# A change to a kernel

A Trainium2 kernel in raw Bass. Each change is traced through the code before it is run; then its result is given, and at the end why.

## The inputs

From the reference program:

~~~python
kernel_name = 'mk_adj_resnorm_d2_adj_r2_a4bab5'
_drawn_inputs = setup_inputs
def setup_inputs(seed: int=0):
    np.random.seed(seed)
    _w = jnp.asarray
    def _rec_inputs():
        import jax
        import jax.numpy as jnp
        _gk = jax.random.key(seed)
        x = -0.001003 + 1 * jax.random.normal(jax.random.fold_in(_gk, 1), (6144, 128), jnp.float32)
        _w = (1.0 + jnp.arange(6144, dtype=jnp.float32)) ** (-0.5)
        _w = _w / _w.mean()
        _pij = jnp.clip(0.000651042 * _w[:, None] * _w[None, :], 0.0, 1.0)
        _a = jax.random.uniform(jax.random.fold_in(_gk, 2), (6144, 6144)) < _pij
        adj = _a.astype(jnp.int32)
        return (x, adj)
    x, adj = _rec_inputs()
    def _L0_gnn_setup():
        import jax, jax.numpy as jnp
        import numpy as np
        M = 6144
        N = 6144
        D = 128
        TEMPERATURE = 0.07
        NEG_PAD = jnp.float32(-2 ** 32 + 1)
        key = jax.random.key(seed)
        k1, k2, k3, k4 = jax.random.split(key, 4)
        xx_anchor = jax.random.normal(k1, (M, D), dtype=jnp.float32)
        inp = jax.random.normal(k2, (N, D), dtype=jnp.float32)
        adj = (jax.random.uniform(k3, (M, N)) < 0.002).astype(jnp.int32)
        limit = jnp.sqrt(6.0 / (D + D)).astype(jnp.float32)
        weight = jax.random.uniform(k4, (D, D), minval=-limit, maxval=limit, dtype=jnp.float32)
        return {'xx_anchor': xx_anchor, 'input': inp, 'adj': adj, 'weight': weight}
    _L0_gnn_all = _L0_gnn_setup()
    _L0_gnn_in = {k: v for k, v in _L0_gnn_all.items() if k in ('input', 'weight')}
    del _L0_gnn_all
    def _L1_gnn_setup():
        import jax, jax.numpy as jnp
        import numpy as np
        N = 4096
        IN_F = 128
        OUT_F = 128
        ALPHA = 0.2
        NEG_INF = -9000000000000000.0
        key = jax.random.key(seed)
        k1, k2, k3, k4, k5 = jax.random.split(key, 5)
        mole_out = jax.random.normal(k1, (N, IN_F), dtype=jnp.float32)
        adj = jax.random.randint(k2, (N, N), 0, 2, dtype=jnp.int32)
        W = jax.random.normal(k3, (IN_F, OUT_F), dtype=jnp.float32) / np.sqrt(IN_F)
        a1 = jax.random.normal(k4, (OUT_F,), dtype=jnp.float32) / np.sqrt(2 * OUT_F)
        a2 = jax.random.normal(k5, (OUT_F,), dtype=jnp.float32) / np.sqrt(2 * OUT_F)
        return {'mole_out': mole_out, 'adj': adj, 'W': W, 'a1': a1, 'a2': a2}
    _L1_gnn_all = _L1_gnn_setup()
    _L1_gnn_in = {k: v for k, v in _L1_gnn_all.items() if k in ('W', 'a1', 'a2')}
    del _L1_gnn_all
    return {'x': x, 'adj': adj, 'L0_gnn_input': _L0_gnn_in['input'], 'L0_gnn_weight': _L0_gnn_in['weight'], 'L1_gnn_W': _L1_gnn_in['W'], 'L1_gnn_a1': _L1_gnn_in['a1'], 'L1_gnn_a2': _L1_gnn_in['a2']}
def setup_inputs(seed=0):
    import zlib
    import numpy as np
    out = dict(_drawn_inputs(seed))
    spreads = {}
    factors = {}
    for name, (base, spread) in spreads.items():
        noise = np.random.default_rng([zlib.crc32(name.encode()), seed]).standard_normal(out[name].shape)
        drawn = base * np.exp(spread * noise) if base else spread * noise
        out[name] = jnp.asarray(drawn.astype(out[name].dtype))
    for name, factor in factors.items():
        out[name] = (out[name] * factor).astype(out[name].dtype)
    return out
~~~

## The kernel

This version passes the check below. Parts that the changes do not touch are left out, as marked.

~~~python
import math
from contextlib import ExitStack
import concourse.bass as bass
from concourse import mybir
P = 128
CHUNK = 512
QUARTERS = 4
LAG = 3
PT_SLOTS = 4
PV_LAG = 2
PARTS = 8
PART_SLOTS = 4
Z_LEAD = 2
GW = 1024
P_SLOTS = 5
HI_SLOTS = 4
LO_SLOTS = 3
LO_LAG = 2
SPLITS = 26
TEMPERATURE = 0.07
SLOPE = 0.2
EPS = 1e-5
SPLIT_SCALE = 64.0
MASK_BIG = 2.0 ** 60
PROB_SHIFT = 14 * math.log(2.0)
ALU = mybir.AluOpType
ACT = mybir.ActivationFunctionType
AX_X = mybir.AxisListType.X
F32, F16, BF16, F32R = mybir.dt.float32, mybir.dt.float16, mybir.dt.bfloat16, mybir.dt.float32r
I32, U8, U16 = mybir.dt.int32, mybir.dt.uint8, mybir.dt.uint16
RMAX = bass.bass_isa.ReduceOp.max
def build(nc, x, adj, inp, w0, w1, a1, a2, edge_rows, out):
    N, D = x.shape
    NB = N // P
    C = N // CHUNK
    QW = N // QUARTERS
    QC = C // QUARTERS
    PB = NB // PARTS
    BPC = CHUNK // P
    NSB = 4
    NPT = 2
    PAIRS = C // 2
    NG = N // GW
    GT = GW // P
    UB = PB // 2
    assert D == P and N == 12 * CHUNK and N % GW == 0
    EXP_SCALE = 1.0 / (TEMPERATURE * SPLIT_SCALE * SPLIT_SCALE)
    with ExitStack() as ctx:
        first = ctx.enter_context(ExitStack())
        def sb(name, shape, dt):
            return ctx.enter_context(nc.sbuf_tensor(name, shape, dt))
        def sem(name):
            return ctx.enter_context(nc.semaphore(name))
        ident = sb("ident", [P, P], F32)
        averager = sb("averager", [P, P], F32)
        w1_sb = sb("w1_sb", [P, P], F32)
        w1_c = sb("w1_c", [P, P + 1], F32)
# ... lines 58 to 61 left out
        x1_all = sb("x1_all", [P, NB, P], F32)
# ... lines 63 to 65 left out
        consts = sb("consts", [P, GT], F32)
        s_top = sb("s_top", [P, 2], F32)
        def sb0(name, shape, dt):
            return first.enter_context(nc.sbuf_tensor(name, shape, dt))
# ... lines 70 to 98 left out
        p1_hi = sb("p1_hi", [P, HI_SLOTS, GW], F32R)
        p1_lo = sb("p1_lo", [P, LO_SLOTS, GW], F32R)
        accT = sb("accT", [P, GW], F32)
        u_w, h_w, ex_w, m_w = (sb(name, [P, GT, P], F32) for name in ("u_w", "h_w", "ex_w", "m_w"))
        y_w = sb("y_w", [P, 2, GT, P], F32)
        mean_rep = sb("mean_rep", [P, P], F32)
        mean_wh = sb("mean_wh", [P, P], F32)
        empty, den, inv = (sb(name, [P, GT], F32) for name in ("empty", "den", "inv"))
        stats8 = sb("stats8", [P, GT, 6], F32)
        moments8 = sb("moments8", [P, GT, 2], F32)
        ve8, rstd8, nbias8 = (sb(name, [P, GT], F32) for name in ("ve8", "rstd8", "nbias8"))
        ps = ctx.enter_context(nc.psum_tensor("ps", [P, 8, CHUNK], F32))
        SCORE0, PT0, PV, MISC = 0, NSB, NSB + NPT, NSB + NPT + 1
        w0_sb, w0T, w1T = (x1_all[:, i, :] for i in range(3))
        def scores_bank(c):
            return ps[:, SCORE0 + c % NSB, :]
# ... lines 115 to 118 left out
        def pairs_of(q):
            return ((q + 1) * QC + 1) // 2
        def row_chunk(par, c):
            return rows[:, par * N + c * CHUNK:par * N + (c + 1) * CHUNK]
        ACC0, R_ROW, OUT3, SPARE = 0, 4, 6, 7
        def split_of(n):
            return (n * SPLITS) % NB < SPLITS
        def splits_before(n):
            return sum(split_of(m) for m in range(n))
        def plains_before(n):
            return n - splits_before(n)
        def acc_half(par, i):
            return ps[:, ACC0 + 2 * par + i, :]
        def out_tile(par, k):
            bank = (ACC0 + 2 * par, ACC0 + 2 * par + 1, OUT3)[k // 3]
            return ps[:, bank, k % 3 * (P + 1):(k % 3 + 1) * (P + 1)]
        def out_dens(par):
            six = ps[:, ACC0 + 2 * par:ACC0 + 2 * par + 2, 0:3 * (P + 1)].rearrange("p b (k d) -> p b k d", d=P + 1)
            two = ps[:, OUT3, 0:2 * (P + 1)].rearrange("p (k d) -> p k d", d=P + 1)
            return six[:, :, :, P:P + 1], two[:, :, P:P + 1]
        def as_six(t):
            return t[:, 0:6].rearrange("p (b k a) -> p b k a", b=2, a=1)
        def as_two(t):
            return t[:, 6:8].rearrange("p (k a) -> p k a", a=1)
        def pair_rows(of, t):
            return of.rearrange("(u p h) d -> u h p d", p=P, h=2)[t // 2, t % 2]
        weights_in = sem("weights_in")
# ... lines 146 to 174 left out
        edges_set, edges_out = sem("edges_set"), [sem(f"edges_out{q}") for q in range(QUARTERS)]
        edgesT_in = [sem(f"edgesT_in{i}") for i in range(PART_SLOTS)]
        s_prod_set, s_set, total_set = sem("s_prod_set"), sem("s_set"), sem("total_set")
        s_part, s_all = sem("s_part"), sem("s_all")
        s1_clamped, s2_shifted = sem("s1_clamped"), sem("s2_shifted")
        r_set, e_set, d_set, r_ready = sem("r_set"), sem("e_set"), sem("d_set"), sem("r_ready")
        vals1_set, vals1_hi_set, vals1_lo_set = sem("vals1_set"), sem("vals1_hi_set"), sem("vals1_lo_set")
# ... lines 182 to 184 left out
        hi_set, hi_used, lo_set, lo_used = sem("hi_set"), sem("hi_used"), sem("lo_set"), sem("lo_used")
        accT_set, out_done = sem("accT_set"), sem("out_done")
        empty_set, den_set, inv1_set = sem("empty_set"), sem("den_set"), sem("inv1_set")
        u1w_set, h_set, hneg_set, ex_set, m_set = (
            sem("u1w_set"), sem("h_set"), sem("hneg_set"), sem("ex_set"), sem("m_set"))
        v1_set, v_set, stats8_set, moments8_set = sem("v1_set"), sem("v_set"), sem("stats8_set"), sem("moments8_set")
        ve8_set, rstd8_set, nbias_set, y_set = sem("ve8_set"), sem("rstd8_set"), sem("nbias_set"), sem("y_set")
        y_out = [sem(f"y_out{i}") for i in range(2)]
        def after(eng, s, count):
            if not isinstance(count, int) or count > 0:
                eng.wait_ge(s, count)
# ... lines 196 to 201 left out
        def tiles(eng, body):
            for t in range(NB + 2):
                body(t, t % 2, t)
# ... lines 205 to 215 left out
        def _(sp):
            inp_rows = inp.rearrange("(b p) d -> p b d", p=P)
            sp.dma_start(w0_sb, w0).then_inc(weights_in, 16)
            sp.dma_start(w1_sb[:], w1).then_inc(weights_in, 16)
            sp.dma_start(a21[:, 1:2], a1.rearrange("(d a) -> d a", a=1)).then_inc(weights_in, 16)
            sp.dma_start(a21[:, 0:1], a2.rearrange("(d a) -> d a", a=1)).then_inc(weights_in, 16)
            for q in range(QUARTERS):
                b = NB // QUARTERS
                dst = rows[:, q * b * P:(q + 1) * b * P].rearrange("p (b d) -> p b d", d=P)
                sp.dma_start(dst, inp_rows[:, q * b:(q + 1) * b, :]).then_inc(inp_in[q], 16)
                if q == 0:
                    sp.dma_start(xq[:], pair_rows(x, 0)).then_inc(xq_in, 16)
                sp.dma_start(adj_sb[:, q, :], pair_rows(adj, 0)[:, q * QW:(q + 1) * QW]).then_inc(adj_in[q], 16)
            def store_edges(t, q):
                sp.wait_ge(edges_set, QUARTERS * t + q + 1)
                sp.dma_start(pair_rows(edge_rows, t)[:, q * QW // 2:(q + 1) * QW // 2], edges[:, q, :]).then_inc(edges_out[q], 16)
            def load_tile(t, par, known):
                if scores_of(known) and known != 0:
                    after(sp, x_turned, t)
                    sp.dma_start(xq[:], pair_rows(x, t)).then_inc(xq_in, 16)
                    for q in range(QUARTERS):
                        after(sp, mask_set, QUARTERS * (t - 1) + q + 1)
                        sp.dma_start(adj_sb[:, q, :], pair_rows(adj, t)[:, q * QW:(q + 1) * QW]).then_inc(adj_in[q], 16)
                        store_edges(t - 1, q)
                if known == NB:
                    for q in range(QUARTERS):
                        store_edges(t - 1, q)
                if known is None or 1 <= known <= NB:
                    after(sp, x1_set, t - 2)
                    sp.dma_start(xr[:, 1 - par, :], pair_rows(x, t - 1)).then_inc(xr_in[1 - par], 16)
            tiles(sp, load_tile)
            for q in range(QUARTERS):
                sp.wait_ge(edges_out[q], 16 * NB)
            sp.wait_ge(masked, PAIRS * NB)
            def move_group(g):
                if g < NG:
                    for i in range(PARTS):
                        after(sp, p1_set, NB * g + (i - PART_SLOTS + 1) * PB)
                        sp.dma_start_transpose(edgesT[:, i % PART_SLOTS],
                                               edge_rows[g * GW:(g + 1) * GW, i * PB * P // 2:(i + 1) * PB * P // 2]
                                               ).then_inc(edgesT_in[i % PART_SLOTS], 16)
                if g > 0:
                    sp.wait_ge(y_set, g)
                    sp.dma_start(out.rearrange("(u p h) d -> p u h d", p=P, h=2)[:, GT // 2 * (g - 1):GT // 2 * g],
                                 y_w[:, (g - 1) % 2].rearrange("p (u h) d -> p u h d", h=2)).then_inc(y_out[(g - 1) % 2], 16)
            for g in range(NG + 1):
                move_group(g)
            for i in range(2):
                sp.wait_ge(y_out[i], 16 * NG // 2)
        @block.gpsimd
        def _(pool):
            nc.gpsimd.memset(ident[:], 0.0).then_inc(const_set, 1)
            nc.gpsimd.memset(consts[:], -0.5).then_inc(const_set, 1)
            nc.gpsimd.memset(averager[:], 1.0 / P).then_inc(avg_set, 1)
            nc.gpsimd.memset(w1_c[:, P:P + 1], 1.0 / P).then_inc(avg_set, 1)
            pool.wait_ge(const_set, 2)
            nc.gpsimd.affine_select(out=ident[:], in_=ident[:], compare_op=ALU.not_equal, fill=1.0, base=0,
                                    pattern=[[-1, P]], channel_multiplier=1).then_inc(ident_set, 1)
# ... lines 274 to 279 left out
            def make_edges(t, q):
                after(pool, edges_out[q], 16 * t)
                pool.wait_ge(mask_set, QUARTERS * t + q + 1)
                nc.gpsimd.tensor_scalar(edge_bytes[:, q, :], neg_mask[:, q, :], 1.0 / MASK_BIG, 1.0, ALU.mult,
                                        ALU.add).then_inc(edges_set, 1)
# ... lines 285 to 298 left out
            def tile_rstd(t, par, known):
# ... lines 300 to 305 left out
                if ends_tile(known):
                    pool.wait_ge(ve_set, t - 1)
                    nc.gpsimd.tensor_tensor(small[:, 4:5], small[:, 3:4], consts[:, 0:1], ALU.pow).then_inc(rstd_set, 1)
                    score_cols(t - 2)
                if ahead:
                    make_edges(t + 1, 1)
            tiles(pool, tile_rstd)
            pool.wait_ge(s_part, 1)
            nc.gpsimd.partition_all_reduce(s_top[:, 1:2], s_top[:, 0:1], P, RMAX).then_inc(s_all, 1)
            def low_part(g, n):
                k = splits_before(n)
                m = SPLITS * g + k
                if g == 0:
                    pool.wait_ge(vals1_hi_set, k + 1)
                    nc.gpsimd.tensor_tensor(vals1_lo[:, k, :], vals1[:, n, :], vals1_hi[:, k, :].bitcast(F32),
                                            ALU.subtract).then_inc(vals1_lo_set, 1)
                pool.wait_ge(hi_set, m + 1)
                after(pool, lo_used, m + 1 - LO_SLOTS)
                nc.gpsimd.tensor_tensor(p1_lo[:, m % LO_SLOTS, :], p1[:, (NB * g + n) % P_SLOTS, :],
                                        p1_hi[:, m % HI_SLOTS, :].bitcast(F32), ALU.subtract).then_inc(lo_set, 1)
            def sum_up(q):
                pool.wait_ge(m_set, q + 1)
                nc.gpsimd.tensor_tensor(m_w[:], m_w[:], x1_all[:, GT * q:GT * (q + 1), :], ALU.add).then_inc(v1_set, 1)
                pool.wait_ge(ex_set, q + 1)
                pool.wait_ge(v1_set, q + 1)
                nc.gpsimd.tensor_tensor(m_w[:], m_w[:], ex_w[:], ALU.add).then_inc(v_set, 1)
            def rstd_of(q):
                pool.wait_ge(ve8_set, q + 1)
                nc.gpsimd.tensor_tensor(rstd8[:], ve8[:], consts[:], ALU.pow).then_inc(rstd8_set, 1)
            for g in range(NG + 1):
                for n in range(NB):
                    if g < NG and split_of(n):
                        low_part(g, n)
                    if g > 0 and n == 17:
                        sum_up(g - 1)
                    if g > 0 and n == 26:
                        rstd_of(g - 1)
        @block.tensor
        def _(pe):
            pe.wait_ge(ident_set, 1)
            pe.wait_ge(weights_in, 64)
            nc.tensor.transpose(ps[:, MISC, 0:P], w0_sb, ident[:])
            nc.tensor.transpose(ps[:, MISC, P:2 * P], w1_sb[:], ident[:]).then_inc(wT_turned, 1)
            pe.wait_ge(wT_copied, 1)
            for k in range(2):
# ... lines 351 to 432 left out
            def spread_r(g):
                for k in range(GT):
                    row = ps[:, R_ROW + k // 4, :].rearrange("p (u d h) -> p u h d", d=P, h=2)[:, k % 4 // 2, k % 2, :]
                    mm = nc.tensor.transpose(row, r_col[:, GT * g + k:GT * g + k + 1].to_broadcast([P, P]), ident[:])
                mm.then_inc(r_ready, 1)
            def low_products(g, k):
                m = SPLITS * g + k
                pe.wait_ge(lo_set, m + 1)
                for i in range(2):
                    mm = nc.tensor.matmul(acc_half(g % 2, i), vals1_hi[:, k, :],
                                          p1_lo[:, m % LO_SLOTS, i * CHUNK:(i + 1) * CHUNK], start=False,
                                          stop=(k == SPLITS - 1))
                mm.then_inc(lo_used, 1)
            def products(g, n):
                if g == 0:
                    pe.wait_ge(vals1_set, n + 1)
                if split_of(n):
# ... lines 450 to 454 left out
                    for v in (vals1_hi, vals1_lo):
                        for i in range(2):
                            mm = nc.tensor.matmul(acc_half(g % 2, i), v[:, k, :],
                                                  p1_hi[:, m % HI_SLOTS, i * CHUNK:(i + 1) * CHUNK],
                                                  start=(n == 0 and v is vals1_hi), stop=False)
                    mm.then_inc(hi_used, 1)
                else:
                    pe.wait_ge(p1_set, NB * g + n + 1)
                    for i in range(2):
                        mm = nc.tensor.matmul(acc_half(g % 2, i), vals1[:, n, :],
                                              p1[:, (NB * g + n) % P_SLOTS, i * CHUNK:(i + 1) * CHUNK],
                                              start=(n == 0), stop=False)
                    mm.then_inc(p1_used, 1)
            def finish_group(q):
                pe.wait_ge(accT_set, q + 1)
                accT_pairs = accT[:].rearrange("d (u p h) -> d u h p", p=P, h=2)
                for k in range(GT):
                    mm = nc.tensor.matmul(out_tile(q % 2, k), accT_pairs[:, k // 2, k % 2, :], w1_c[:], start=True, stop=True)
                mm.then_inc(out_done, 1)
            def mean_of_wh():
                pe.wait_ge(total_set, NB)
                nc.tensor.matmul(ps[:, SPARE, 0:P], x1_total[:], averager[:], start=True, stop=True).then_inc(mean_turned, 1)
                pe.wait_ge(mean_repd, 1)
                nc.tensor.matmul(ps[:, SPARE, P:2 * P], mean_rep[:], w1_c[:, 0:P], start=True, stop=True).then_inc(mean_made, 1)
            pe.wait_ge(masked, PAIRS * NB)
            pe.wait_ge(r_set, 1)
            spread_r(0)
            for g in range(NG):
                after(pe, u1w_set, g - 1)
                for n in range(NB):
                    if n == NB - 3 and g < NG - 1:
                        pe.wait_ge(p1_set, NB * (g + 1))
# ... lines 487 to 489 left out
                    if split_of(n) and k >= 0:
                        low_products(g, k)
                    if n == 5 and g > 0:
                        finish_group(g - 1)
                    if n == 8 and g == 0:
                        mean_of_wh()
                for k in range(SPLITS - LO_LAG, SPLITS):
                    low_products(g, k)
            finish_group(NG - 1)
        @block.scalar
        def _(act):
            act.wait_ge(wT_turned, 1)
            nc.scalar.copy(w0T, ps[:, MISC, 0:P])
            nc.scalar.copy(w1T, ps[:, MISC, P:2 * P]).then_inc(wT_copied, 1)
            def inpT_out(c):
                act.wait_ge(inp_turned, c + 1)
                nc.scalar.copy(row_chunk(1, c), ps[:, PT0 + c % 2, :]).then_inc(inpT_copied, 1)
            def z_high(c):
# ... lines 508 to 558 left out
            def make_vals1(n):
                nc.scalar.activation(vals1[:, n, :], x1_all[:, n, :], ACT.Identity, scale=d_col[:, n:n + 1],
                                     bias=d_col[:, n:n + 1]).then_inc(vals1_set, 1)
                if split_of(n):
                    act.wait_ge(vals1_set, n + 1)
                    nc.scalar.copy(vals1_hi[:, splits_before(n), :], vals1[:, n, :]).then_inc(vals1_hi_set, 1)
            def high_part(g, n):
                m = SPLITS * g + splits_before(n)
                act.wait_ge(p1_set, NB * g + n + 1)
                after(act, hi_used, m + 1 - HI_SLOTS)
                after(act, lo_set, m + 1 - HI_SLOTS)
                nc.scalar.copy(p1_hi[:, m % HI_SLOTS, :], p1[:, (NB * g + n) % P_SLOTS, :]).then_inc(hi_set, 1)
            def acc_out(q):
                act.wait_ge(lo_used, SPLITS * (q + 1))
                after(act, out_done, q)
                nc.scalar.copy(accT[:], ps[:, ACC0 + 2 * (q % 2):ACC0 + 2 * (q % 2) + 2, :].rearrange("p b w -> p (b w)")
                               ).then_inc(accT_set, 1)
            def elu_parts(q):
                act.wait_ge(u1w_set, q + 1)
                act.wait_ge(inv1_set, q + 1)
                for k in range(GT):
                    op = nc.scalar.activation(h_w[:, k, :], u_w[:, k, :], ACT.Copy, scale=inv[:, k:k + 1])
                op.then_inc(h_set, 1)
                act.wait_ge(h_set, q + 1)
                nc.scalar.activation(ex_w[:], h_w[:], ACT.Relu, scale=-1.0).then_inc(hneg_set, 1)
                nc.scalar.activation(m_w[:], h_w[:], ACT.Relu).then_inc(m_set, 1)
                act.wait_ge(hneg_set, q + 1)
                nc.scalar.activation(ex_w[:], ex_w[:], ACT.Exp, scale=-1.0).then_inc(ex_set, 1)
            def normalize(q):
                act.wait_ge(nbias_set, q + 1)
                if q >= 2:
                    act.wait_ge(y_out[q % 2], 16 * (q // 2))
                for k in range(GT):
                    op = nc.scalar.activation(y_w[:, q % 2, k, :], m_w[:, k, :], ACT.Identity, scale=rstd8[:, k:k + 1],
                                              bias=nbias8[:, k:k + 1])
                op.then_inc(y_set, 1)
            for n in range(4):
                make_vals1(n)
            for g in range(NG + 1):
                for n in range(NB):
# ... lines 599 to 602 left out
                    if g < NG and split_of(n):
                        high_part(g, n)
                    if g > 0 and n == 14:
                        elu_parts(g - 1)
                    if g > 0 and n == 30:
                        normalize(g - 1)
        @block.vector
        def _(dve):
            dve.wait_ge(wa_made, 1)
            nc.vector.tensor_tensor(w1_c[:, 0:P], w1_sb[:], ps[:, PV, 2 * P:3 * P], ALU.subtract).then_inc(w1_centred, 1)
            nc.vector.tensor_copy(wa_rep[:].rearrange("p a d -> p (a d)"), ps[:, PV, 0:2 * P]).then_inc(wa_copied, 1)
            inp_v = rows[:, 0:N].rearrange("p (b d) -> p b d", d=P)
# ... lines 615 to 638 left out
            def tile_steps(t, par, known):
                for c in range(C):
# ... lines 641 to 705 left out
                    if c == C - 1 and scores_of(known):
# ... lines 707 to 710 left out
                        nc.vector.tensor_scalar(exp_bias[:, par:par + 1], row_max[:], -EXP_SCALE, PROB_SHIFT, ALU.mult,
                                                ALU.add).then_inc(bias_set, 1)
            tiles(dve, tile_steps)
            dve.wait_ge(s_set, NB)
            nc.vector.reduce_max(s_top[:, 0:1], s_cols[:, 0, :], AX_X).then_inc(s_part, 1)
            dve.wait_ge(s_all, 1)
            nc.vector.tensor_scalar(shifted[:, 1, :], s_cols[:, 1, :], s_top[:, 1:2], 0.0, ALU.add, ALU.max).then_inc(s1_clamped, 1)
            nc.vector.tensor_scalar(shifted[:, 0, :], s_cols[:, 0, :], s_top[:, 1:2], None, ALU.subtract).then_inc(s2_shifted, 1)
            dve.wait_ge(e_set, 1)
            def weights(g, n):
                part = n // PB
                if n == 0:
                    dve.wait_ge(r_ready, g + 1)
                if n % PB == 0:
                    dve.wait_ge(edgesT_in[part % PART_SLOTS], 16 * (PARTS // PART_SLOTS * g + part // PART_SLOTS + 1))
                old = NB * g + n - P_SLOTS
                if old >= 0:
                    og, on = old // NB, old % NB
                    if split_of(on):
                        dve.wait_ge(lo_set, SPLITS * og + splits_before(on) + 1)
                    else:
                        dve.wait_ge(p1_used, (NB - SPLITS) * og + plains_before(on) + 1)
                nc.vector.scalar_tensor_tensor(out=p1[:, (NB * g + n) % P_SLOTS, :],
                                               in0=ps[:, R_ROW:R_ROW + 2, :].rearrange("p b w -> p (b w)"),
                                               scalar=e_col[:, n:n + 1],
                                               in1=edgesT_bytes[:, part % PART_SLOTS, n % PB // 2, n % 2, :],
                                               op0=ALU.max, op1=ALU.mult).then_inc(p1_set, 1)
            def mean_steps():
                dve.wait_ge(mean_turned, 1)
                nc.vector.tensor_scalar(mean_rep[:], ps[:, SPARE, 0:P], 1.0 / NB, None, ALU.mult).then_inc(mean_repd, 1)
                dve.wait_ge(mean_made, 1)
                nc.vector.tensor_copy(mean_wh[:], ps[:, SPARE, P:2 * P]).then_inc(mean_set, 1)
                dve.wait_ge(mean_set, 1)
            def denominators(q):
                dve.wait_ge(out_done, q + 1)
                for part, of in ((as_six, out_dens(q % 2)[0]), (as_two, out_dens(q % 2)[1])):
                    op = nc.vector.tensor_scalar(part(empty), of, 0.0, None, ALU.is_equal)
                op.then_inc(empty_set, 1)
                dve.wait_ge(empty_set, q + 1)
                for part, of in ((as_six, out_dens(q % 2)[0]), (as_two, out_dens(q % 2)[1])):
                    op = nc.vector.tensor_tensor(part(den), of, part(empty), ALU.add)
                op.then_inc(den_set, 1)
            def numerators(q):
                dve.wait_ge(den_set, q + 1)
                nc.vector.reciprocal(inv[:], den[:]).then_inc(inv1_set, 1)
                for k in range(GT):
                    op = nc.vector.scalar_tensor_tensor(out=u_w[:, k, :], in0=mean_wh[:], scalar=empty[:, k:k + 1],
                                                        in1=out_tile(q % 2, k)[:, 0:P], op0=ALU.mult, op1=ALU.add)
                op.then_inc(u1w_set, 1)
            def statistics(q):
                dve.wait_ge(v_set, q + 1)
                for k in range(GT):
                    op = nc.vector.bn_stats(stats8[:, k, :], m_w[:, k, :])
                op.then_inc(stats8_set, 1)
                dve.wait_ge(stats8_set, q + 1)
                for k in range(GT):
                    op = nc.vector.bn_aggr(moments8[:, k, :], stats8[:, k, :])
                op.then_inc(moments8_set, 1)
                dve.wait_ge(moments8_set, q + 1)
                nc.vector.tensor_scalar(ve8[:].rearrange("p (k a) -> p k a", a=1), moments8[:, :, 1:2], EPS, None,
                                        ALU.add).then_inc(ve8_set, 1)
            def shift_of(q):
                dve.wait_ge(rstd8_set, q + 1)
                nc.vector.scalar_tensor_tensor(out=nbias8[:].rearrange("p (k a) -> p k a", a=1), in0=moments8[:, :, 0:1],
                                               scalar=-1.0, in1=rstd8[:].rearrange("p (k a) -> p k a", a=1),
                                               op0=ALU.mult, op1=ALU.mult).then_inc(nbias_set, 1)
            for g in range(NG + 1):
                for n in range(NB):
                    if g < NG:
                        weights(g, n)
                    if g == 0 and n == 12:
                        mean_steps()
                    if g > 0 and n == 10:
                        denominators(g - 1)
                    if g > 0 and n == 11:
                        numerators(g - 1)
                    if g > 0 and n == 25:
                        statistics(g - 1)
                    if g > 0 and n == 30:
                        shift_of(g - 1)
def kernel(x, adj, L0_gnn_input, L0_gnn_weight, L1_gnn_W, L1_gnn_a1, L1_gnn_a2):
    import numpy as np
    import concourse.bacc as bacc
    from concourse.bass_utils import run_bass_kernel_spmd
    nc = bacc.Bacc("TRN2", target_bir_lowering=False, num_devices=1)
    given = {"x": x, "adj": adj, "inp": L0_gnn_input, "w0": L0_gnn_weight, "w1": L1_gnn_W, "a1": L1_gnn_a1,
             "a2": L1_gnn_a2}
    arrays = {name: np.ascontiguousarray(a) for name, a in given.items()}
    aps = [nc.dram_tensor(name, a.shape, mybir.dt.from_np(a.dtype), kind="ExternalInput").ap()
           for name, a in arrays.items()]
    out = nc.dram_tensor("out", arrays["x"].shape, F32, kind="ExternalOutput").ap()
    edge_rows = nc.dram_tensor("edge_rows", (arrays["adj"].shape[0], arrays["adj"].shape[1] // 2), U16, kind="Internal").ap()
    build(nc, *aps, edge_rows, out)
    result = run_bass_kernel_spmd(nc, [arrays], core_ids=[0])
    return result.results[0]["out"]
~~~

## The check

Each version is built for the chip and then run in the instruction-level simulator with its race detector on. The run must end, and the outputs must be finite and agree with the reference within bounds. A version can fail by a data race, a semaphore race, a deadlock, NaN or inf, wrong values, a read of memory that it has not written, or a refusal by the build. The simulator fills memory that was never written with NaN and refuses most reads of bytes that still belong to an earlier tile.

## Change 1, to the kernel above

~~~diff
--- before.py
+++ after.py
@@ -12,11 +12,11 @@
 PART_SLOTS = 4
 Z_LEAD = 2
 GW = 1024
-P_SLOTS = 5
-HI_SLOTS = 4
-LO_SLOTS = 3
+P_SLOTS = 8
+HI_SLOTS = 5
+LO_SLOTS = 4
 LO_LAG = 2
-SPLITS = 26
+SPLITS = 30
 TEMPERATURE = 0.07
 SLOPE = 0.2
 EPS = 1e-5
@@ -28,7 +28,6 @@
 AX_X = mybir.AxisListType.X
 F32, F16, BF16, F32R = mybir.dt.float32, mybir.dt.float16, mybir.dt.bfloat16, mybir.dt.float32r
 I32, U8, U16 = mybir.dt.int32, mybir.dt.uint8, mybir.dt.uint16
-RMAX = bass.bass_isa.ReduceOp.max
 def build(nc, x, adj, inp, w0, w1, a1, a2, edge_rows, out):
     N, D = x.shape
     NB = N // P
@@ -99,14 +98,14 @@
         p1_hi = sb("p1_hi", [P, HI_SLOTS, GW], F32R)
         p1_lo = sb("p1_lo", [P, LO_SLOTS, GW], F32R)
         accT = sb("accT", [P, GW], F32)
-        u_w, h_w, ex_w, m_w = (sb(name, [P, GT, P], F32) for name in ("u_w", "h_w", "ex_w", "m_w"))
+        u_w, neg_w, v_w = (sb(name, [P, GT, P], F32) for name in ("u_w", "neg_w", "v_w"))
         y_w = sb("y_w", [P, 2, GT, P], F32)
         mean_rep = sb("mean_rep", [P, P], F32)
         mean_wh = sb("mean_wh", [P, P], F32)
         empty, den, inv = (sb(name, [P, GT], F32) for name in ("empty", "den", "inv"))
         stats8 = sb("stats8", [P, GT, 6], F32)
         moments8 = sb("moments8", [P, GT, 2], F32)
-        ve8, rstd8, nbias8 = (sb(name, [P, GT], F32) for name in ("ve8", "rstd8", "nbias8"))
+        ve8, rstd8, scaled8, nbias8 = (sb(name, [P, GT], F32) for name in ("ve8", "rstd8", "scaled8", "nbias8"))
         ps = ctx.enter_context(nc.psum_tensor("ps", [P, 8, CHUNK], F32))
         SCORE0, PT0, PV, MISC = 0, NSB, NSB + NPT, NSB + NPT + 1
         w0_sb, w0T, w1T = (x1_all[:, i, :] for i in range(3))
@@ -120,7 +119,8 @@
             return ((q + 1) * QC + 1) // 2
         def row_chunk(par, c):
             return rows[:, par * N + c * CHUNK:par * N + (c + 1) * CHUNK]
-        ACC0, R_ROW, OUT3, SPARE = 0, 4, 6, 7
+        ACC0, R_ROW, EX0, OUT3 = 0, 4, 6, 7
+        SPARE = EX0
         def split_of(n):
             return (n * SPLITS) % NB < SPLITS
         def splits_before(n):
@@ -129,17 +129,22 @@
             return n - splits_before(n)
         def acc_half(par, i):
             return ps[:, ACC0 + 2 * par + i, :]
-        def out_tile(par, k):
-            bank = (ACC0 + 2 * par, ACC0 + 2 * par + 1, OUT3)[k // 3]
-            return ps[:, bank, k % 3 * (P + 1):(k % 3 + 1) * (P + 1)]
-        def out_dens(par):
-            six = ps[:, ACC0 + 2 * par:ACC0 + 2 * par + 2, 0:3 * (P + 1)].rearrange("p b (k d) -> p b k d", d=P + 1)
-            two = ps[:, OUT3, 0:2 * (P + 1)].rearrange("p (k d) -> p k d", d=P + 1)
-            return six[:, :, :, P:P + 1], two[:, :, P:P + 1]
-        def as_six(t):
-            return t[:, 0:6].rearrange("p (b k a) -> p b k a", b=2, a=1)
-        def as_two(t):
-            return t[:, 6:8].rearrange("p (k a) -> p k a", a=1)
+        def out_place(q, k):
+            par = q % 2
+            if q < NG - 1:
+                return (ACC0 + 2 * par, ACC0 + 2 * par + 1, OUT3)[k // 3], k % 3
+            return (ACC0 + 2 * par + k // 4, k % 4) if k % 4 < 3 else (R_ROW + k // 4, 0)
+        def out_tile(q, k):
+            bank, i = out_place(q, k)
+            return ps[:, bank, i * (P + 1):(i + 1) * (P + 1)]
+        def h_rows(par):
+            return ps[:, ACC0 + 2 * par:ACC0 + 2 * par + 2, :].rearrange("p b (k d) -> p (b k) d", d=P)
+        ex_rows = ps[:, EX0:EX0 + 2, :].rearrange("p b (k d) -> p (b k) d", d=P)
+        units = [(q, 0, GT) for q in range(NG - 1)] + [(NG - 1, 0, GT // 2), (NG - 1, GT // 2, GT)]
+        def units_of(g):
+            return [w for w, unit in enumerate(units) if unit[0] == g]
+        def units_until(g):
+            return sum(unit[0] < g for unit in units)
         def pair_rows(of, t):
             return of.rearrange("(u p h) d -> u h p d", p=P, h=2)[t // 2, t % 2]
         weights_in = sem("weights_in")
@@ -175,7 +180,7 @@
         edges_set, edges_out = sem("edges_set"), [sem(f"edges_out{q}") for q in range(QUARTERS)]
         edgesT_in = [sem(f"edgesT_in{i}") for i in range(PART_SLOTS)]
         s_prod_set, s_set, total_set = sem("s_prod_set"), sem("s_set"), sem("total_set")
-        s_part, s_all = sem("s_part"), sem("s_all")
+        s_part, s_spread, s_all = sem("s_part"), sem("s_spread"), sem("s_all")
         s1_clamped, s2_shifted = sem("s1_clamped"), sem("s2_shifted")
         r_set, e_set, d_set, r_ready = sem("r_set"), sem("e_set"), sem("d_set"), sem("r_ready")
         vals1_set, vals1_hi_set, vals1_lo_set = sem("vals1_set"), sem("vals1_hi_set"), sem("vals1_lo_set")
@@ -185,10 +190,10 @@
         hi_set, hi_used, lo_set, lo_used = sem("hi_set"), sem("hi_used"), sem("lo_set"), sem("lo_used")
         accT_set, out_done = sem("accT_set"), sem("out_done")
         empty_set, den_set, inv1_set = sem("empty_set"), sem("den_set"), sem("inv1_set")
-        u1w_set, h_set, hneg_set, ex_set, m_set = (
-            sem("u1w_set"), sem("h_set"), sem("hneg_set"), sem("ex_set"), sem("m_set"))
+        u1w_set, h_set, hneg_set, ex_set = sem("u1w_set"), sem("h_set"), sem("hneg_set"), sem("ex_set")
         v1_set, v_set, stats8_set, moments8_set = sem("v1_set"), sem("v_set"), sem("stats8_set"), sem("moments8_set")
-        ve8_set, rstd8_set, nbias_set, y_set = sem("ve8_set"), sem("rstd8_set"), sem("nbias_set"), sem("y_set")
+        ve8_set, rstd8_set, scaled8_set, nbias_set = sem("ve8_set"), sem("rstd8_set"), sem("scaled8_set"), sem("nbias_set")
+        y_set, y_rest_set = sem("y_set"), sem("y_rest_set")
         y_out = [sem(f"y_out{i}") for i in range(2)]
         def after(eng, s, count):
             if not isinstance(count, int) or count > 0:
@@ -255,13 +260,16 @@
                                                edge_rows[g * GW:(g + 1) * GW, i * PB * P // 2:(i + 1) * PB * P // 2]
                                                ).then_inc(edgesT_in[i % PART_SLOTS], 16)
                 if g > 0:
-                    sp.wait_ge(y_set, g)
-                    sp.dma_start(out.rearrange("(u p h) d -> p u h d", p=P, h=2)[:, GT // 2 * (g - 1):GT // 2 * g],
-                                 y_w[:, (g - 1) % 2].rearrange("p (u h) d -> p u h d", h=2)).then_inc(y_out[(g - 1) % 2], 16)
+                    for w in units_of(g - 1):
+                        q, lo, hi = units[w]
+                        sp.wait_ge(y_set, w + 1)
+                        after(sp, y_rest_set, w - (NG - 2))
+                        sp.dma_start(out.rearrange("(u p h) d -> p u h d", p=P, h=2)[:, (GT * q + lo) // 2:(GT * q + hi) // 2],
+                                     y_w[:, q % 2, lo:hi].rearrange("p (u h) d -> p u h d", h=2)).then_inc(y_out[q % 2], 16)
             for g in range(NG + 1):
                 move_group(g)
             for i in range(2):
-                sp.wait_ge(y_out[i], 16 * NG // 2)
+                sp.wait_ge(y_out[i], 16 * sum(unit[0] % 2 == i for unit in units))
         @block.gpsimd
         def _(pool):
             nc.gpsimd.memset(ident[:], 0.0).then_inc(const_set, 1)
@@ -310,8 +318,6 @@
                 if ahead:
                     make_edges(t + 1, 1)
             tiles(pool, tile_rstd)
-            pool.wait_ge(s_part, 1)
-            nc.gpsimd.partition_all_reduce(s_top[:, 1:2], s_top[:, 0:1], P, RMAX).then_inc(s_all, 1)
             def low_part(g, n):
                 k = splits_before(n)
                 m = SPLITS * g + k
@@ -323,23 +329,24 @@
                 after(pool, lo_used, m + 1 - LO_SLOTS)
                 nc.gpsimd.tensor_tensor(p1_lo[:, m % LO_SLOTS, :], p1[:, (NB * g + n) % P_SLOTS, :],
                                         p1_hi[:, m % HI_SLOTS, :].bitcast(F32), ALU.subtract).then_inc(lo_set, 1)
-            def sum_up(q):
-                pool.wait_ge(m_set, q + 1)
-                nc.gpsimd.tensor_tensor(m_w[:], m_w[:], x1_all[:, GT * q:GT * (q + 1), :], ALU.add).then_inc(v1_set, 1)
-                pool.wait_ge(ex_set, q + 1)
-                pool.wait_ge(v1_set, q + 1)
-                nc.gpsimd.tensor_tensor(m_w[:], m_w[:], ex_w[:], ALU.add).then_inc(v_set, 1)
-            def rstd_of(q):
-                pool.wait_ge(ve8_set, q + 1)
-                nc.gpsimd.tensor_tensor(rstd8[:], ve8[:], consts[:], ALU.pow).then_inc(rstd8_set, 1)
+            def rstd_of(w):
+                q, lo, hi = units[w]
+                column = slice(lo, hi)
+                pool.wait_ge(moments8_set, w + 1)
+                nc.gpsimd.tensor_scalar(ve8[:, column].rearrange("p (k a) -> p k a", a=1), moments8[:, column, 1:2], EPS, None,
+                                        ALU.add).then_inc(ve8_set, 1)
+                pool.wait_ge(ve8_set, w + 1)
+                nc.gpsimd.tensor_tensor(rstd8[:, column], ve8[:, column], consts[:, column], ALU.pow).then_inc(rstd8_set, 1)
+                pool.wait_ge(rstd8_set, w + 1)
+                nc.gpsimd.tensor_tensor(scaled8[:, column].rearrange("p (k a) -> p k a", a=1), moments8[:, column, 0:1],
+                                        rstd8[:, column].rearrange("p (k a) -> p k a", a=1), ALU.mult).then_inc(scaled8_set, 1)
             for g in range(NG + 1):
                 for n in range(NB):
                     if g < NG and split_of(n):
                         low_part(g, n)
-                    if g > 0 and n == 17:
-                        sum_up(g - 1)
                     if g > 0 and n == 26:
-                        rstd_of(g - 1)
+                        for w in units_of(g - 1):
+                            rstd_of(w)
         @block.tensor
         def _(pe):
             pe.wait_ge(ident_set, 1)
@@ -465,11 +472,13 @@
                                               p1[:, (NB * g + n) % P_SLOTS, i * CHUNK:(i + 1) * CHUNK],
                                               start=(n == 0), stop=False)
                     mm.then_inc(p1_used, 1)
-            def finish_group(q):
+            def finish_unit(w):
+                q, lo, hi = units[w]
                 pe.wait_ge(accT_set, q + 1)
+                after(pe, v_set, w if q < NG - 1 else NG - 1)
                 accT_pairs = accT[:].rearrange("d (u p h) -> d u h p", p=P, h=2)
-                for k in range(GT):
-                    mm = nc.tensor.matmul(out_tile(q % 2, k), accT_pairs[:, k // 2, k % 2, :], w1_c[:], start=True, stop=True)
+                for k in range(lo, hi):
+                    mm = nc.tensor.matmul(out_tile(q, k), accT_pairs[:, k // 2, k % 2, :], w1_c[:], start=True, stop=True)
                 mm.then_inc(out_done, 1)
             def mean_of_wh():
                 pe.wait_ge(total_set, NB)
@@ -477,10 +486,12 @@
                 pe.wait_ge(mean_repd, 1)
                 nc.tensor.matmul(ps[:, SPARE, P:2 * P], mean_rep[:], w1_c[:, 0:P], start=True, stop=True).then_inc(mean_made, 1)
             pe.wait_ge(masked, PAIRS * NB)
+            pe.wait_ge(s_part, 1)
+            nc.tensor.transpose(ps[:, SPARE, 2 * P:3 * P], s_top[:, 0:1].to_broadcast([P, P]), ident[:]).then_inc(s_spread, 1)
             pe.wait_ge(r_set, 1)
             spread_r(0)
             for g in range(NG):
-                after(pe, u1w_set, g - 1)
+                after(pe, v1_set, g - 1)
                 for n in range(NB):
                     if n == NB - 3 and g < NG - 1:
                         pe.wait_ge(p1_set, NB * (g + 1))
@@ -490,12 +501,14 @@
                     if split_of(n) and k >= 0:
                         low_products(g, k)
                     if n == 5 and g > 0:
-                        finish_group(g - 1)
+                        for w in units_of(g - 1):
+                            finish_unit(w)
                     if n == 8 and g == 0:
                         mean_of_wh()
                 for k in range(SPLITS - LO_LAG, SPLITS):
                     low_products(g, k)
-            finish_group(NG - 1)
+            for w in units_of(NG - 1):
+                finish_unit(w)
         @block.scalar
         def _(act):
             act.wait_ge(wT_turned, 1)
@@ -570,27 +583,34 @@
                 nc.scalar.copy(p1_hi[:, m % HI_SLOTS, :], p1[:, (NB * g + n) % P_SLOTS, :]).then_inc(hi_set, 1)
             def acc_out(q):
                 act.wait_ge(lo_used, SPLITS * (q + 1))
-                after(act, out_done, q)
+                after(act, out_done, units_until(q))
                 nc.scalar.copy(accT[:], ps[:, ACC0 + 2 * (q % 2):ACC0 + 2 * (q % 2) + 2, :].rearrange("p b w -> p (b w)")
                                ).then_inc(accT_set, 1)
-            def elu_parts(q):
-                act.wait_ge(u1w_set, q + 1)
-                act.wait_ge(inv1_set, q + 1)
-                for k in range(GT):
-                    op = nc.scalar.activation(h_w[:, k, :], u_w[:, k, :], ACT.Copy, scale=inv[:, k:k + 1])
+            def elu_parts(w):
+                q, lo, hi = units[w]
+                h = h_rows(q % 2)
+                act.wait_ge(u1w_set, w + 1)
+                act.wait_ge(inv1_set, w + 1)
+                for k in range(lo, hi):
+                    op = nc.scalar.activation(h[:, k, :], u_w[:, k, :], ACT.Copy, scale=inv[:, k:k + 1])
                 op.then_inc(h_set, 1)
-                act.wait_ge(h_set, q + 1)
-                nc.scalar.activation(ex_w[:], h_w[:], ACT.Relu, scale=-1.0).then_inc(hneg_set, 1)
-                nc.scalar.activation(m_w[:], h_w[:], ACT.Relu).then_inc(m_set, 1)
-                act.wait_ge(hneg_set, q + 1)
-                nc.scalar.activation(ex_w[:], ex_w[:], ACT.Exp, scale=-1.0).then_inc(ex_set, 1)
-            def normalize(q):
-                act.wait_ge(nbias_set, q + 1)
+                act.wait_ge(h_set, w + 1)
+                after(act, ex_set, w if q < NG - 1 else NG - 1)
+                nc.scalar.activation(neg_w[:, lo:hi, :], h[:, lo:hi, :], ACT.Relu, scale=-1.0).then_inc(hneg_set, 1)
+                act.wait_ge(hneg_set, w + 1)
+                after(act, v_set, w if q < NG - 1 else NG - 1)
+                nc.scalar.activation(ex_rows[:, lo:hi, :], neg_w[:, lo:hi, :], ACT.Exp, scale=-1.0).then_inc(ex_set, 1)
+            def normalize(w):
+                q, lo, hi = units[w]
+                act.wait_ge(scaled8_set, w + 1)
+                nc.scalar.activation(nbias8[:, lo:hi], scaled8[:, lo:hi], ACT.Copy, scale=-1.0).then_inc(nbias_set, 1)
+                act.wait_ge(nbias_set, w + 1)
                 if q >= 2:
                     act.wait_ge(y_out[q % 2], 16 * (q // 2))
-                for k in range(GT):
-                    op = nc.scalar.activation(y_w[:, q % 2, k, :], m_w[:, k, :], ACT.Identity, scale=rstd8[:, k:k + 1],
-                                              bias=nbias8[:, k:k + 1])
+                for k in range(lo, hi):
+                    if q < NG - 1 or k % 2 == 0:
+                        op = nc.scalar.activation(y_w[:, q % 2, k, :], v_w[:, k, :], ACT.Identity, scale=rstd8[:, k:k + 1],
+                                                  bias=nbias8[:, k:k + 1])
                 op.then_inc(y_set, 1)
             for n in range(4):
                 make_vals1(n)
@@ -603,9 +623,11 @@
                     if g < NG and split_of(n):
                         high_part(g, n)
                     if g > 0 and n == 14:
-                        elu_parts(g - 1)
+                        for w in units_of(g - 1):
+                            elu_parts(w)
                     if g > 0 and n == 30:
-                        normalize(g - 1)
+                        for w in units_of(g - 1):
+                            normalize(w)
         @block.vector
         def _(dve):
             dve.wait_ge(wa_made, 1)
@@ -713,6 +735,8 @@
             tiles(dve, tile_steps)
             dve.wait_ge(s_set, NB)
             nc.vector.reduce_max(s_top[:, 0:1], s_cols[:, 0, :], AX_X).then_inc(s_part, 1)
+            dve.wait_ge(s_spread, 1)
+            nc.vector.reduce_max(s_top[:, 1:2], ps[:, SPARE, 2 * P:3 * P], AX_X).then_inc(s_all, 1)
             dve.wait_ge(s_all, 1)
             nc.vector.tensor_scalar(shifted[:, 1, :], s_cols[:, 1, :], s_top[:, 1:2], 0.0, ALU.add, ALU.max).then_inc(s1_clamped, 1)
             nc.vector.tensor_scalar(shifted[:, 0, :], s_cols[:, 0, :], s_top[:, 1:2], None, ALU.subtract).then_inc(s2_shifted, 1)
@@ -741,53 +765,83 @@
                 dve.wait_ge(mean_made, 1)
                 nc.vector.tensor_copy(mean_wh[:], ps[:, SPARE, P:2 * P]).then_inc(mean_set, 1)
                 dve.wait_ge(mean_set, 1)
-            def denominators(q):
-                dve.wait_ge(out_done, q + 1)
-                for part, of in ((as_six, out_dens(q % 2)[0]), (as_two, out_dens(q % 2)[1])):
-                    op = nc.vector.tensor_scalar(part(empty), of, 0.0, None, ALU.is_equal)
+            def denominators(w):
+                q, lo, hi = units[w]
+                starts = [a for a in range(lo, hi) if a == lo or out_place(q, a)[1] == 0]
+                runs = list(zip(starts, starts[1:] + [hi]))
+                dve.wait_ge(out_done, w + 1)
+                def den_of(a, b):
+                    bank, i = out_place(q, a)
+                    return ps[:, bank, i * (P + 1):(i + b - a) * (P + 1)].rearrange("p (k d) -> p k d", d=P + 1)[:, :, P:P + 1]
+                for a, b in runs:
+                    op = nc.vector.tensor_scalar(empty[:, a:b].rearrange("p (k a) -> p k a", a=1), den_of(a, b), 0.0, None,
+                                                 ALU.is_equal)
                 op.then_inc(empty_set, 1)
-                dve.wait_ge(empty_set, q + 1)
-                for part, of in ((as_six, out_dens(q % 2)[0]), (as_two, out_dens(q % 2)[1])):
-                    op = nc.vector.tensor_tensor(part(den), of, part(empty), ALU.add)
+                dve.wait_ge(empty_set, w + 1)
+                for a, b in runs:
+                    op = nc.vector.tensor_tensor(den[:, a:b].rearrange("p (k a) -> p k a", a=1), den_of(a, b),
+                                                 empty[:, a:b].rearrange("p (k a) -> p k a", a=1), ALU.add)
                 op.then_inc(den_set, 1)
-            def numerators(q):
-                dve.wait_ge(den_set, q + 1)
-                nc.vector.reciprocal(inv[:], den[:]).then_inc(inv1_set, 1)
-                for k in range(GT):
+            def numerators(w):
+                q, lo, hi = units[w]
+                dve.wait_ge(den_set, w + 1)
+                nc.vector.reciprocal(inv[:, lo:hi], den[:, lo:hi]).then_inc(inv1_set, 1)
+                for k in range(lo, hi):
                     op = nc.vector.scalar_tensor_tensor(out=u_w[:, k, :], in0=mean_wh[:], scalar=empty[:, k:k + 1],
-                                                        in1=out_tile(q % 2, k)[:, 0:P], op0=ALU.mult, op1=ALU.add)
+                                                        in1=out_tile(q, k)[:, 0:P], op0=ALU.mult, op1=ALU.add)
                 op.then_inc(u1w_set, 1)
-            def statistics(q):
-                dve.wait_ge(v_set, q + 1)
-                for k in range(GT):
-                    op = nc.vector.bn_stats(stats8[:, k, :], m_w[:, k, :])
+            def sum_up(w):
+                q, lo, hi = units[w]
+                dve.wait_ge(hneg_set, w + 1)
+                if q >= 1:
+                    dve.wait_ge(y_set, w if q < NG - 1 else NG - 1)
+                nc.vector.scalar_tensor_tensor(out=v_w[:, lo:hi, :], in0=h_rows(q % 2)[:, lo:hi, :], scalar=0.0,
+                                               in1=x1_all[:, GT * q + lo:GT * q + hi, :], op0=ALU.max,
+                                               op1=ALU.add).then_inc(v1_set, 1)
+                dve.wait_ge(ex_set, w + 1)
+                dve.wait_ge(v1_set, w + 1)
+                nc.vector.tensor_tensor(v_w[:, lo:hi, :], ex_rows[:, lo:hi, :], v_w[:, lo:hi, :], ALU.add).then_inc(v_set, 1)
+            def statistics(w):
+                q, lo, hi = units[w]
+                dve.wait_ge(v_set, w + 1)
+                for k in range(lo, hi):
+                    op = nc.vector.bn_stats(stats8[:, k, :], v_w[:, k, :])
                 op.then_inc(stats8_set, 1)
-                dve.wait_ge(stats8_set, q + 1)
-                for k in range(GT):
+                dve.wait_ge(stats8_set, w + 1)
+                for k in range(lo, hi):
                     op = nc.vector.bn_aggr(moments8[:, k, :], stats8[:, k, :])
                 op.then_inc(moments8_set, 1)
-                dve.wait_ge(moments8_set, q + 1)
-                nc.vector.tensor_scalar(ve8[:].rearrange("p (k a) -> p k a", a=1), moments8[:, :, 1:2], EPS, None,
-                                        ALU.add).then_inc(ve8_set, 1)
-            def shift_of(q):
-                dve.wait_ge(rstd8_set, q + 1)
-                nc.vector.scalar_tensor_tensor(out=nbias8[:].rearrange("p (k a) -> p k a", a=1), in0=moments8[:, :, 0:1],
-                                               scalar=-1.0, in1=rstd8[:].rearrange("p (k a) -> p k a", a=1),
-                                               op0=ALU.mult, op1=ALU.mult).then_inc(nbias_set, 1)
-            for g in range(NG + 1):
+            def normalize_rest(w):
+                q, lo, hi = units[w]
+                dve.wait_ge(rstd8_set, w + 1)
+                if w == units_of(NG - 1)[0]:
+                    dve.wait_ge(y_out[q % 2], 16 * (q // 2))
+                for k in range(lo + 1, hi, 2):
+                    op = nc.vector.tensor_scalar(y_w[:, q % 2, k, :], v_w[:, k, :], moments8[:, k, 0:1], rstd8[:, k:k + 1],
+                                                 ALU.subtract, ALU.mult)
+                op.then_inc(y_rest_set, 1)
+            for g in range(NG):
                 for n in range(NB):
-                    if g < NG:
-                        weights(g, n)
+                    weights(g, n)
                     if g == 0 and n == 12:
                         mean_steps()
-                    if g > 0 and n == 10:
-                        denominators(g - 1)
-                    if g > 0 and n == 11:
-                        numerators(g - 1)
-                    if g > 0 and n == 25:
-                        statistics(g - 1)
-                    if g > 0 and n == 30:
-                        shift_of(g - 1)
+                    if g > 0:
+                        for w in units_of(g - 1):
+                            if n == 12:
+                                denominators(w)
+                                numerators(w)
+                            if n == 20:
+                                sum_up(w)
+                            if n == 26:
+                                statistics(w)
+            for w in units_of(NG - 1):
+                denominators(w)
+                numerators(w)
+            for w in units_of(NG - 1):
+                sum_up(w)
+                statistics(w)
+            for w in units_of(NG - 1):
+                normalize_rest(w)
 def kernel(x, adj, L0_gnn_input, L0_gnn_weight, L1_gnn_W, L1_gnn_a1, L1_gnn_a2):
     import numpy as np
     import concourse.bacc as bacc
~~~

### Trace

**Step 1. The hunks.**
- Constants: `P_SLOTS` 5→8, `HI_SLOTS` 4→5, `LO_SLOTS` 3→4, `SPLITS` 26→30. They touch p1, p1_hi, p1_lo, the split tables and every count using SPLITS. RMAX is removed.
- Buffers: h_w, ex_w, m_w are replaced by neg_w, v_w; scaled8 is added.
- Banks: EX0=6 (ex_rows in banks 6 and 7), OUT3=7, SPARE=6. `out_place`, `h_rows`, `units` are new.
- Semaphores: s_spread, scaled8_set, y_rest_set are added; m_set is removed.
- SP: stores go per unit.
- Pool: the all-reduce and `sum_up` are removed; `rstd_of` gains the EPS add and a product.
- PE: a transpose of s_top, `finish_unit`, and a v1_set wait at each group start.
- ACT: h goes to PSUM, exp goes to PSUM, nbias8 is made here.
- DVE: the max of the spread row, `sum_up`, `normalize_rest`; the last group has two units.

**Step 2. Numbers.** NB=48, NG=6, GT=8, PB=6. Units 0..4 are whole groups, 5=(5,0,4), 6=(5,4,8). `split_of(n)` is 5n mod 8 < 5, so n mod 8 in {0,2,4,5,7}: 30 of 48, matching SPLITS. n=0 is split, so `start=(n == 0 and v is vals1_hi)` still opens each accumulation.

**Step 3. Are the deeper slots reused safely?** For g=0, n=8, old=0 is split: DVE waits `lo_set` 1. That Pool op waited `hi_set` 1, so both the ACT and Pool reads of slot 0 are over. For n=9, old=1 is plain: `p1_used` ≥ 18·0+0+1. For g=1, n=0, old=40 is split: lo_set ≥ splits_before(40)+1 = 26. For g=5, n=47, old=279 gives og=5, on=39, split. p1_hi slot m%5 waits both hi_used and lo_set at m-4. p1_lo slot m%4 waits lo_used m-3. At n=45 PE waits p1_set 48(g+1); weights 47 needs lo_set of 39, whose low slot was released by products PE already issued at a lag of two splits. No cycle appears.

**Step 4. The s_top path.** Does bank 6 (old PV) still have a reader when PE writes `ps[:, SPARE, 2 * P:3 * P]`? PE waits `s_part`, incremented after `dve.wait_ge(s_set, NB)`, i.e. after the last tile's score columns, which descend from the last x1. The last PV reader is in left-out code (ACT's tile_steps), but data dependence places it before s_set. The transpose gives out[i,j]=s_top[j], fp32 to fp32, and the max along the free axis is the all-partition max. `s_spread` guards the read and `s_all` the use. The PE mean products enter bank 6 at n=8, after p1_set waits, hence after the DVE read.

**Step 5. Removed Pool wait.** Pool no longer waits s_part before writing vals1_lo. It waits `vals1_hi_set`; that copy follows vals1, scaled by d_col, itself derived from the shifted columns after s_all. So the order remains transitively. Placement over the first phase's buffers is in left-out lines.

**Step 6. Accumulator banks.** Group g=2 starts in banks 0,1 where unit 0's h lives. `after(pe, v1_set, g - 1)` needs 1. The v1 op is the last h reader, and it waited hneg_set, so ACT's h reads are over. For g=5 the count is 4, unit 3. DVE does this at n=20 of the preceding group, so PE cannot be stuck.

**Step 7. Bank 7 is shared by out tiles 6,7 and ex_rows.** Unit 1's out tiles wait `v_set` ≥ 1, so sum_up(0) has read bank 7. In the other direction, exp of unit w comes after h_set, after u1w_set w+1, after DVE read tiles 6,7. Exp also waits v_set ≥ w before rewriting both banks. Bank 6's mean was copied at g=0 n=12, before u1w_set 1 on the same DVE stream with `mean_set` waited. Ordered.

**Step 8. Last group.** k=0..2 go to bank 2, k=3 to bank 4, k=4..6 to bank 3, k=7 to bank 5. Are R_ROW banks 4,5 still read? accT_set 6 follows lo_used 180, and PE's own plain products waited all p1_set, so weights are over. Unit 5 h fills bank 2 while DVE may read banks 3,5 of unit 6. Exp uses bank 6, then bank 7. No bank is shared by different engines at once. Denominator runs are (0,3),(3,4) and (4,7),(7,8); for other groups (0,3),(3,6),(6,8). All are within 387 columns.

**Step 9. h over the out tiles.** ACT writes h after u1w_set w+1 and inv1_set w+1; the denominator reads ended at den_set, waited by DVE before numerators. u_w rewriting by numerators(w) follows sum_up(w-1), which waited hneg after h_set. neg_w rewriting waits ex_set ≥ w.

**Step 10. v_w, moments8, rstd8.** sum_up(w), w≥1, waits y_set ≥ w, so ACT finished normalize(w-1), and that had waited scaled8_set w. Hence statistics(w) cannot overwrite moments8 under Pool, nor rstd_of(w) overwrite rstd8 or scaled8 under ACT. For unit 6 the wait stays at 5, but the columns are 4..7 and unit 5 has 0..3. nbias8 is waited before use. DVE's `normalize_rest` reads moments8 after rstd8_set, behind Pool's moments8_set wait.

**Step 11. Output stores.** Unit 5 waits y_set 6 and y_rest_set 1; unit 6 waits 7 and 2. ACT writes rows 0,2,4,6; DVE writes 1,3,5,7. Both wait y_out[1] ≥ 32 (units 1,3). ACT waits 32 again for unit 6: can unit 5's store meet it? That store is issued only after y_set 6, behind ACT's own wait for 32, so the first 32 are already in. Final totals are 48 for parity 0 and 64 for parity 1, every issued store counted.

**Step 12. Progress.** In group g≥1: PE finishes the unit at n=5; DVE waits out_done at n=12 after weights 12; ACT's elu at n=14 needs u1w; DVE at n=20 needs exp; Pool at n=26 needs moments after weights 26; ACT at n=30 needs scaled8. SP waits y_set only after all eight transposes of g, the last needing p1_set 48g+24. The tail runs den/num for both units, then sums, and ACT takes both elu first: no loop.

**Step 13. Legality and values.** Each DVE op has at most one PSUM input: h with x1_all, ex_rows with v_w, a tile with mean_wh. PSUM writes are fp32. Pool touches only SBUF. The value is max(h,0)+x1+exp(-relu(-h)), as before; (v-mean)·rstd equals the scale and bias form.

**Step 14. Space.** Printed growth is 12+4+4 KiB for slots and about 4 KiB if the split tables have SPLITS rows, less 4 KiB for one removed wide buffer. The declarations in left-out lines prevent a total; the shapes visible from use suggest near 200 KiB against about 208.

**Step 15. Weighing.** No printed line yields a fault. The riskiest new access is exp into bank 7, shared with out tiles, closed by `act.wait_ge(u1w_set, w + 1)` one way and PE's `after(pe, v_set, ...)` the other. The remaining risk lies in unseen space and overlay of buffers. The forecast is a pass.

Verdict before the run: it passes the check (chance of passing: 80 in 100).

### Result

The version passed the check. It also gave the right result on a Trainium2 chip.

## Why change 1 passed

A near version failed with a data race:

~~~text
PsumBankConflict: PSUM bank conflict (core 0): DVE READ(ps) and the earlier Activation READ(ps) both use PSUM bank 0, partitions 0-31, and nothing orders them: the earlier instruction is Activation instruction #1500 and engine DVE is only synchronized with Activation instructions through #1499.
Prior Instruction I-18783 : ACT Activation wait:S[h_set]>=1 out=[dt.float32@neg_w_set:[[1024, 128], [1, 1024]]] in=[dt.float32@ps_set:[[4096, 128], [1, 1024]], 0, -1, 0] func=ActivationFunctionType.Relu  update:S[hneg_set]++1
[cut]
~~~

From that version to this one (the hunks that bear on the fault; 3 others are left out):

~~~diff
--- before.py
+++ after.py
@@ -783,9 +789,9 @@
                 for k in range(lo, hi):
                     op = nc.vector.scalar_tensor_tensor(out=u_w[:, k, :], in0=mean_wh[:], scalar=empty[:, k:k + 1],
-                                                        in1=out_tile(q % 2, k)[:, 0:P], op0=ALU.mult, op1=ALU.add)
+                                                        in1=out_tile(q, k)[:, 0:P], op0=ALU.mult, op1=ALU.add)
                 op.then_inc(u1w_set, 1)
             def sum_up(w):
                 q, lo, hi = units[w]
-                dve.wait_ge(h_set, w + 1)
+                dve.wait_ge(hneg_set, w + 1)
                 if q >= 1:
                     dve.wait_ge(y_set, w if q < NG - 1 else NG - 1)
~~~

The easiest place to break is the ELU step, now that `h` lies in PSUM. ACT's Relu reads `h[:, lo:hi, :]` from the accumulator banks, and DVE's `sum_up` reads the same `h_rows`. Both only read, so a check of data dependences alone would let them overlap. The line that keeps them apart is `dve.wait_ge(hneg_set, w + 1)`, because that Relu increments `hneg_set`.

The near version had `dve.wait_ge(h_set, w + 1)`. That covers the Copies that wrote `h`, but not the Relu after them. The message fits: the Relu is Activation #1500, it waits `S[h_set]>=1`, updates `hneg_set` and reads 1024 fp32, which is two banks. DVE was synchronized only through #1499, likely the last Copy, which raises `h_set`. Bank 0 and the count 1 give unit 0. The DVE instruction is cut from the message; it is likely the `scalar_tensor_tensor` with `in0=h_rows(...)`.

The deciding rule is in the message and in the Trainium skill's PSUM page: two engines may not use one bank and quadrant at once, reads against reads included. The page measured ScalarE-read with VectorE-read collisions on trn2. The near version on a chip: not run. In the old kernel `h_w` was in SBUF and Pool did the sum, so this pair did not exist.

The trace in hindsight. The forecast was right. Step 6 decided it: v1 "waited hneg_set, so ACT's h reads are over". It used this to order PE's next write and did not name the read-read conflict.

Step 8, "PE's own plain products waited all p1_set", is false: n=47 is split, so the last plain wait is for 287 of 288. The full count arrives through `lo_set`, `hi_set` and ACT's `p1_set` wait.

Step 9, "u_w rewriting by numerators(w) follows sum_up(w-1)", is false for w=6: `numerators(6)` precedes `sum_up(5)`. Columns 4 to 7 against 0 to 3 protect it. Step 9's "neg_w rewriting waits ex_set ≥ w" and step 7's "Exp also waits v_set ≥ w" are also false for w=6: both counts stay at `NG - 1`, which is 5. The same columns protect `neg_w`, and unit 6's exp writes bank 7 while unit 5's lies in bank 6.

Steps 4, 5 and 14 rested partly on left-out lines. The pass settles the space doubt, and in the simulator the ordering of first-phase accesses.

To carry over. When an intermediate moves from SBUF to PSUM, list every reader on every engine and check that a second engine's read waits for the first engine's read of that bank to complete, not only for the write.
